# A change to a kernel

A Trainium2 kernel in raw Bass. Each change is traced through the code before it is run; then its result is given, and at the end why.

## The inputs

The reference program's inputs, by name, type and shape:

~~~text
x: float32 [16, 512, 64]
adj: float32 [16, 512, 512]
L1_gnn_W: float32 [64, 64]
L2_gnn_weight: float32 [4, 1, 64, 64]
L2_gnn_bias: float32 [1, 1, 64]
L3_gnn_weight: float32 [64, 64]
L3_gnn_bias: float32 [64]
~~~

## The kernel

This version passes the check below. Lines that stand in the diff are not repeated here, as marked.

~~~python
import concourse.bass as bass
from concourse import mybir
from contextlib import ExitStack
F32 = mybir.dt.float32
F32R = mybir.dt.float32r
BF16 = mybir.dt.bfloat16
ALU = mybir.AluOpType
ACT = mybir.ActivationFunctionType
AX = mybir.AxisListType
SLOTS = 4
EPS = 1e-5
MEAN, LINEAR, CHEB0, XT, CHEB1, CHEB2, CONV = range(7)
STAGES = 7
NORMS = {MEAN: 0, LINEAR: 1, CHEB2: 2, CONV: 3}
# ... lines 15 to 21 stand in the diff
    tiles = nodes // P
    jobs = SLOTS * tiles
    groups = graphs // SLOTS
    steps = STAGES * SLOTS
    wide = 2 * feat
    assert wide == P and graphs % SLOTS == 0
    a_view = adj.rearrange("b (t p) m -> b p t m", p=P)
    x_view = x.rearrange("b (t p) f -> b p t f", p=P)
    out_view = out.rearrange("b (t p) f -> b p t f", p=P)
    ctx = ExitStack()
    with ctx:
        def sb(name, shape, dt=F32):
            return ctx.enter_context(nc.sbuf_tensor(name, shape, dt))
        def sem(name):
            return ctx.enter_context(nc.semaphore(name))
        a_rows = [sb(f"a_rows{g}", [P, tiles, nodes]) for g in range(SLOTS)]
        at_hi = sb("at_hi", [P, 2, SLOTS, tiles, nodes], F32R)
        at_lo = sb("at_lo", [P, 2, SLOTS, tiles, nodes], F32R)
        centred = [sb(f"centred{g}", [P, tiles, feat]) for g in range(SLOTS)]
        xf = [sb(f"xf{g}", [P, tiles, feat]) for g in range(SLOTS)]
        xb = [sb(f"xb{g}", [P, tiles, feat]) for g in range(SLOTS)]
# ... lines 43 to 49 stand in the diff
        summed = sb("summed", [P, nodes], BF16)
        cols = SLOTS * tiles
        rowsum = sb("rowsum", [P, cols])
        clipped = sb("clipped", [P, cols])
        inv_deg = sb("inv_deg", [P, cols])
        inv_sum = sb("inv_sum", [P, cols])
        d = sb("d", [P, cols])
        inv_d = sb("inv_d", [P, cols])
        feat_sum = sb("feat_sum", [P, cols])
        variance = sb("variance", [P, cols])
        var_eps = sb("var_eps", [P, cols])
        rstd = sb("rstd", [P, cols])
        minus_half = sb("minus_half", [P, cols])
        eps = sb("eps", [P, cols])
        ident = sb("ident", [P, P])
        fold_m = {s: sb(f"fold_m{s}", [P, wide]) for s in OPERANDS}
        fold_v0 = sb("fold_v0", [P, wide])
        w1_rows = sb("w1_rows", [feat, wide])
        w2_sb = sb("w2_sb", [P, 4, feat])
        b2_sb = sb("b2_sb", [P, 1, feat])
        b3_sb = sb("b3_sb", [P, 1, feat])
        w_sum = sb("w_sum", [P, 8])
        w_tmp = sb("w_tmp", [P, 2, feat])
        pt = [ctx.enter_context(nc.psum_tensor(f"pt{r}", [P, nodes], F32)) for r in range(2)]
        turned = [ctx.enter_context(nc.psum_tensor(f"turned{r}", [P, nodes], F32)) for r in range(2)]
        folded = [ctx.enter_context(nc.psum_tensor(f"folded{g}", [P, tiles, wide], F32))
                  for g in range(SLOTS)]
        a_loaded = [sem(f"a_loaded{g}") for g in range(SLOTS)]
        x_loaded = [sem(f"x_loaded{g}") for g in range(SLOTS)]
        xf_free = [sem(f"xf_free{g}") for g in range(SLOTS)]
        weights_loaded = sem("weights_loaded")
        turned_done = sem("turned_done")
        product_done = sem("product_done")
        fold_done = sem("fold_done")
        w1_turned = sem("w1_turned")
        at_hi_done = sem("at_hi_done")
        rows_summed = sem("rows_summed")
        pt_copied = sem("pt_copied")
        squared = sem("squared")
        hi_done = sem("hi_done")
        at_lo_done = sem("at_lo_done")
        feat_summed = sem("feat_summed")
        centred_done = sem("centred_done")
        part_done = sem("part_done")
        y_done = sem("y_done")
        cheb_done = sem("cheb_done")
        variance_done = sem("variance_done")
        norm_done = sem("norm_done")
        dx_done = sem("dx_done")
# ... lines 99 to 104 stand in the diff
        var_done = sem("var_done")
        rstd_done = sem("rstd_done")
        biased_done = sem("biased_done")
        over_d_done = sem("over_d_done")
        d_done = sem("d_done")
        inv_d_done = sem("inv_d_done")
        def step_count(i, s, g):
            return i * steps + s * SLOTS + g + 1
        def norm_count(i, s, g):
            return i * (len(NORMS) * SLOTS) + NORMS[s] * SLOTS + g + 1
        def operand_count(i, s, g):
            return i * (len(OPERANDS) * SLOTS) + OPERANDS[s] * SLOTS + g + 1
        def part_count(i, s, g):
            return i * (len(PARTS) * SLOTS) + PARTS[s] * SLOTS + g + 1
        def cheb_count(i, s, g):
            return i * (2 * SLOTS) + (s == CHEB1) * SLOTS + g + 1
        def biased_count(i, s, g):
            return i * (2 * SLOTS) + (s == CHEB2) * SLOTS + g + 1
        def slot_count(i, g):
            return i * SLOTS + g + 1
        def job_count(i, job):
            return i * jobs + job + 1
        def cols_of(t, g):
# ... lines 128 to 142 stand in the diff
            def load_a(p, g):
                sp.dma_start(a_rows[g][:, :, :], a_view[p * SLOTS + g]).then_inc(a_loaded[g], 16)
            def load_x(p, g):
                sp.dma_start(centred[g][:, :, :], x_view[p * SLOTS + g]).then_inc(x_loaded[g], 16)
            def reload_a(p):
                for g in range(SLOTS):
                    sp.wait_ge(turned_done, job_count(p - 1, g * tiles + tiles - 1))
                    sp.wait_ge(rows_summed, job_count(p - 1, g * tiles + tiles - 1))
                    load_a(p, g)
            def reload_x(p):
                for g in range(SLOTS):
                    sp.wait_ge(y_done, norm_count(p - 1, MEAN, g))
                    load_x(p, g)
            def store(i):
                for g in range(SLOTS):
                    sp.wait_ge(norm_done, norm_count(i, CONV, g))
                    sp.dma_start(out_view[i * SLOTS + g], xf[g][:, :, :]).then_inc(xf_free[g], 16)
            for g in range(SLOTS):
                load_a(0, g)
                load_x(0, g)
            reload_a(1)
            with sp.Fori(0, groups - 2) as i:
                reload_x(i + 1)
                reload_a(i + 2)
                store(i)
            reload_x(groups - 1)
            store(groups - 2)
            store(groups - 1)
            for g in range(SLOTS):
                sp.wait_ge(xf_free[g], 16 * groups + 16)
        @block.tensor
        def _(pe):
            def turn(p, job):
# ... lines 176 to 182 stand in the diff
                                               a_rows[g][:, t, c * P:(c + 1) * P], ident[:, :])
# ... lines 184 to 190 stand in the diff
                    for u in range(tiles // 2):
                        last = nc.tensor.transpose(pt[r][:, u * P:(u + 1) * P],
                                                   x_over_d[g][:, 2 * u:2 * u + 2, :], ident[:, :])
                    last.then_inc(product_done, 1)
                    return
                if s == MEAN:
                    pe.wait_ge(at_lo_done, job_count(i, g * tiles + tiles - 1))
                pe.wait_ge(lo_done, operand_count(i, s, g))
                for c in range(tiles):
                    for a in (at_hi, at_lo):
                        last = nc.tensor.matmul(pt[r][:, :], operand[g][:, c, :], a[:, i % 2, g, c, :],
                                                start=(c == 0 and a is at_hi),
                                                stop=(c == tiles - 1 and a is at_lo))
                last.then_inc(product_done, 1)
# ... lines 205 to 210 stand in the diff
                        last = nc.tensor.matmul(folded[g][:, 2 * u:2 * u + 2, feat:wide],
                                                pt_sb[r][:, u * P:(u + 1) * P], fold_v0[:, :],
                                                start=False, stop=False, skip_group_check=True)
                    last.then_inc(fold_done, 1)
                    return
                for t in range(tiles):
                    last = nc.tensor.matmul(folded[g][:, t, :], pt_sb[r][:, t * P:(t + 1) * P],
                                            fold_m[s][:, :],
# ... lines 219 to 239 stand in the diff
        @block.scalar
        def _(act):
            act.dma_start(w1_rows[:, 0:feat], w1).then_inc(weights_loaded, 16)
            act.dma_start(w1_rows[:, feat:wide], w1).then_inc(weights_loaded, 16)
            for half in (0, feat):
                act.dma_start(w2_sb[half:half + feat, :, :],
                              w2.rearrange("k o c d -> c (k o) d")).then_inc(weights_loaded, 16)
                act.dma_start(fold_m[CONV][half:half + feat, 0:feat], w3).then_inc(weights_loaded, 16)
            act.dma_start(b2_sb[:, 0, :], b2[0, 0, :].partition_broadcast(P)).then_inc(weights_loaded, 16)
            act.dma_start(b3_sb[:, 0, :], b3.partition_broadcast(P)).then_inc(weights_loaded, 16)
            def turned_hi(p, job):
                g, c = job // tiles, job % tiles
                act.wait_ge(turned_done, job_count(p, job))
                nc.scalar.activation(at_hi[:, p % 2, g, c, :], turned[job % 2][:, :],
                                     ACT.Copy).then_inc(at_hi_done, 1)
            def sum_rows(p, job):
# ... lines 256 to 264 stand in the diff
                                     accum_out=rowsum[:, job:job + 1]).then_inc(rows_summed, 1)
# ... lines 266 to 278 stand in the diff
                if not isinstance(p, int):
                    act.wait_ge(product_done, step_count(p - 1, CONV, g))
                nc.scalar.activation(operand[g][:, :, 0:feat], centred[g][:, :, :],
                                     ACT.Copy).then_inc(hi_done, 1)
            def hi(i, s, g):
                if s == LINEAR:
                    act.wait_ge(dx_done, slot_count(i, g))
                    src = dx[g]
                elif s in (CHEB0, CHEB1):
                    act.wait_ge(cheb_done, cheb_count(i, s, g))
                    src = xf[g]
                else:
                    act.wait_ge(norm_done, norm_count(i, s, g))
# ... lines 292 to 323 stand in the diff
        @block.vector
        def _(dve):
            count = [0]
            def setup(ins):
                count[0] += 1
                ins.then_inc(setup_done, 1)
                dve.wait_ge(setup_done, count[0])
            def sum_feat(p, g):
                dve.wait_ge(x_loaded[g], 16 * p + 16)
                nc.vector.tensor_reduce(cols_of(feat_sum, g), centred[g][:, :, :], AX.X, ALU.add)\
                    .then_inc(feat_summed, 1)
            def centre(p, g):
                dve.wait_ge(feat_summed, slot_count(p, g))
                nc.vector.scalar_tensor_tensor(centred[g][:, :, :], by_row(feat_sum, g), -1.0 / feat,
                                               centred[g][:, :, :], ALU.mult, ALU.add)\
                    .then_inc(centred_done, 1)
            def lo_first(p, g):
                dve.wait_ge(hi_done, operand_count(p, MEAN, g))
                nc.vector.tensor_tensor(operand[g][:, :, feat:wide], centred[g][:, :, :],
                                        operand[g][:, :, 0:feat].bitcast(F32), ALU.subtract)\
                    .then_inc(lo_done, 1)
            def turned_lo(p, job):
                g, c = job // tiles, job % tiles
                dve.wait_ge(at_hi_done, job_count(p, job))
# ... lines 348 to 360 stand in the diff
                    dve.wait_ge(cheb_done, cheb_count(i, CHEB1, SLOTS - 1))
                elif s == CHEB1 or s == CHEB0 and g > 0:
                    dve.wait_ge(cheb_done, cheb_count(i, s, g) - 1)
                elif s in (MEAN, CHEB2) and g > 0:
# ... lines 365 to 371 stand in the diff
                elif s in (CHEB0, CHEB1):
                    factor = -1.0 if s == CHEB0 else -2.0
                    nc.vector.scalar_tensor_tensor(part[:, :, :], own, factor, by_row(inv_sum, g),
                                                   ALU.mult, ALU.mult).then_inc(part_done, 1)
                    dve.wait_ge(part_done, part_count(i, s, g))
                    if s == CHEB0:
                        dve.wait_ge(biased_done, biased_count(i, LINEAR, g))
                        dve.wait_ge(over_d_done, slot_count(i, g))
                    nc.vector.tensor_tensor(xf[g][:, :, :], part[:, :, :], dx[g][:, :, :], ALU.add)\
                        .then_inc(cheb_done, 1)
                    return
                elif s == CHEB2:
                    nc.vector.scalar_tensor_tensor(part[:, :, :], folded[g][:, :, feat:wide], -1.0,
                                                   by_row(d, g), ALU.mult, ALU.mult).then_inc(part_done, 1)
                    residual = xb[g]
                elif s == LINEAR:
                    residual = xf[g]
                else:
                    dve.wait_ge(biased_done, biased_count(i, CHEB2, g))
                    residual = xb[g]
# ... lines 392 to 398 stand in the diff
                nc.vector.tensor_reduce(cols_of(variance, g), square[:, :, :], AX.X, ALU.add)\
                    .then_inc(variance_done, 1)
            def normalise(i, s, g):
# ... lines 402 to 412 stand in the diff
                dve.wait_ge(hi_done, operand_count(i, FEEDS[s], g))
                src = dx[g] if s == LINEAR else xf[g]
                nc.vector.tensor_tensor(operand[g][:, :, feat:wide], src[:, :, :],
                                        operand[g][:, :, 0:feat].bitcast(F32), ALU.subtract)\
                    .then_inc(lo_done, 1)
            for g in range(SLOTS):
                nc.vector.memset(xf[g][:, 0, 0:1], 0.0).then_inc(xf_free[g], 16)
            setup(nc.vector.memset(minus_half[:, :], -0.5))
            setup(nc.vector.memset(eps[:, :], EPS))
# ... lines 422 to 441 stand in the diff
            nc.vector.tensor_reduce(w_sum[:, 6:7], b2_sb[:, 0, :], AX.X, ALU.add)
            setup(nc.vector.tensor_reduce(w_sum[:, 7:8], b3_sb[:, 0, :], AX.X, ALU.add))
            setup(nc.vector.scalar_tensor_tensor(w2_sb[:, :, :], w_sum[:, 0:4].unsqueeze(2).broadcast_to([P, 4, feat]),
                                                 -1.0 / feat, w2_sb[:, :, :], ALU.mult, ALU.add))
            for n, w in enumerate((w1_t, w3_c, b2_sb[:, 0, :], b3_sb[:, 0, :])):
                setup(nc.vector.scalar_tensor_tensor(w, w_sum[:, 4 + n:5 + n].broadcast_to([P, feat]),
                                                     -1.0 / feat, w, ALU.mult, ALU.add))
            w_k = [w2_sb[:, k, :] for k in range(4)]
            v1, v2, v3 = (fold_m[s][:, feat:wide] for s in (CHEB0, CHEB1, CHEB2))
            setup(nc.vector.tensor_scalar(v3, w_k[3], 2.0, None, ALU.mult))
            setup(nc.vector.scalar_tensor_tensor(v2, w_k[3], 2.0, w_k[2], ALU.mult, ALU.add))
            setup(nc.vector.tensor_scalar(v2, v2, 2.0, None, ALU.mult))
            setup(nc.vector.scalar_tensor_tensor(w_tmp[:, 0, :], w_k[3], 3.0, w_k[1], ALU.mult, ALU.add))
            setup(nc.vector.scalar_tensor_tensor(v1, w_k[2], 2.0, w_tmp[:, 0, :], ALU.mult, ALU.add))
            setup(nc.vector.tensor_tensor(w_tmp[:, 0, :], w_k[0], w_k[1], ALU.add))
            setup(nc.vector.tensor_tensor(w_tmp[:, 1, :], w_k[2], w_k[3], ALU.add))
            for h in range(2):
                rows = slice(h * feat, (h + 1) * feat)
                ins = nc.vector.scalar_tensor_tensor(fold_v0[rows, rows], w_tmp[rows, 0, :], -1.0,
# ... lines 461 to 498 stand in the diff
        @block.gpsimd
        def _(pool):
            nc.gpsimd.memset(ident[:, :], 0.0).then_inc(ident_started, 1)
# ... lines 502 to 514 stand in the diff
                                        ALU.add).then_inc(var_done, 1)
                pool.wait_ge(var_done, norm_count(i, s, g))
                nc.gpsimd.tensor_tensor(cols_of(rstd, g), cols_of(var_eps, g), cols_of(minus_half, g),
                                        ALU.pow).then_inc(rstd_done, 1)
            def add_bias(i, s, g):
                bias = b2_sb if s == LINEAR else b3_sb
                pool.wait_ge(norm_done, norm_count(i, s, g))
                nc.gpsimd.tensor_tensor(xb[g][:, :, :], xf[g][:, :, :], bias[:, :, :].broadcast_to([P, tiles, feat]),
# ... lines 523 to 546 stand in the diff
_INS = ['x', 'adj', 'L1_gnn_W', 'L2_gnn_weight', 'L2_gnn_bias', 'L3_gnn_weight', 'L3_gnn_bias']
_OUTS = [((16, 512, 64), 'float32')]
def kernel(**inputs):
    import numpy as _np
    import concourse.bacc as _bacc
    from concourse import mybir as _mybir
    from concourse.bass_utils import run_bass_kernel_spmd as _run
    nc = _bacc.Bacc("TRN2", target_bir_lowering=False, num_devices=1)
    arrays, args = {}, []
    for name in _INS:
        a = _np.ascontiguousarray(inputs[name])
        arrays[f"in_{name}_dram"] = a
        args.append(nc.dram_tensor(f"in_{name}_dram", a.shape, _mybir.dt.from_np(a.dtype), kind="ExternalInput").ap())
    for i, (shape, dtype) in enumerate(_OUTS):
        dt = _mybir.dt.from_np(_np.dtype(dtype))
        args.append(nc.dram_tensor(f"out_{i}_dram", shape, dt, kind="ExternalOutput").ap())
    resnorm_kernel(nc, *args)
    r = _run(nc, [arrays], core_ids=[0])
    got = tuple(r.results[0][f"out_{i}_dram"] for i in range(len(_OUTS)))
    return got[0]
~~~

## The check

Each version is built for the chip and then run in the instruction-level simulator with its race detector on. The run must end, and the outputs must be finite and agree with the reference within bounds. A version can fail by a data race, a semaphore race, a deadlock, NaN or inf, wrong values, a read of memory that it has not written, or a refusal by the build. The simulator fills memory that was never written with NaN and refuses most reads of bytes that still belong to an earlier tile.

## Change 1, to the kernel above

~~~diff
--- before.py
+++ after.py
@@ -15,7 +15,7 @@
 OPERANDS = {MEAN: 0, LINEAR: 1, CHEB0: 2, CHEB1: 3, CHEB2: 4, CONV: 5}
 FEEDS = {MEAN: LINEAR, LINEAR: CHEB0, CHEB0: CHEB1, CHEB1: CHEB2, CHEB2: CONV}
 PARTS = {MEAN: 0, CHEB0: 1, CHEB1: 2, CHEB2: 3}
-JOB_STAGES = (MEAN, LINEAR, CHEB0, CHEB1)
+JOB_STAGES = (LINEAR, CHEB0, XT, CHEB1)
 def resnorm_kernel(nc, x, adj, w1, w2, b2, w3, b3, out):
     graphs, nodes, feat = x.shape
     P = 128
@@ -43,7 +43,7 @@
         x_over_d = [sb(f"x_over_d{g}", [P, tiles, feat]) for g in range(SLOTS)]
         dx = [sb(f"dx{g}", [P, tiles, feat]) for g in range(SLOTS)]
         operand = [sb(f"operand{g}", [P, tiles, wide], F32R) for g in range(SLOTS)]
-        y = [sb(f"y{r}", [P, tiles, feat]) for r in range(2)]
+        y = [sb(f"y{g}", [P, tiles, feat]) for g in range(SLOTS)]
         part = sb("part", [P, tiles, feat])
         square = sb("square", [P, tiles, feat])
         pt_sb = [sb(f"pt_sb{r}", [P, nodes]) for r in range(2)]
@@ -99,6 +99,7 @@
         lo_done = sem("lo_done")
         clip_done = sem("clip_done")
         stats_done = sem("stats_done")
+        eyes_done = sem("eyes_done")
         setup_done = sem("setup_done")
         ident_started = sem("ident_started")
         ident_done = sem("ident_done")
@@ -128,15 +129,15 @@
             return t[:, g * tiles:(g + 1) * tiles]
         def by_row(t, g):
             return cols_of(t, g).unsqueeze(2).broadcast_to([P, tiles, feat])
-        def stage_slot(n):
-            return n // SLOTS, n % SLOTS
-        def job_at(n):
-            s, g = stage_slot(n)
-            if s not in JOB_STAGES:
+        def steps_of(i, last_group):
+            own = [(i, s, g) for s in range(LINEAR, STAGES) for g in range(SLOTS)]
+            return own if last_group else own + [(i + 1, MEAN, g) for g in range(SLOTS)]
+        def job_at(s, g, last_group):
+            if last_group or s not in JOB_STAGES:
                 return None
             return JOB_STAGES.index(s) * SLOTS + g
-        EYE_V = {CHEB0: 0, CHEB1: 1, CHEB2: 2}
-        SETUP_STEPS = 25
+        EYES = (MEAN, CHEB0, CHEB1, CHEB2)
+        SETUP_STEPS = 21
         block = ctx.enter_context(nc.Block())
         @block.sync
         def _(sp):
@@ -176,7 +177,7 @@
                 g, c = job // tiles, job % tiles
                 if c == 0:
                     pe.wait_ge(a_loaded[g], 16 * p + 16)
-                if not (isinstance(p, int) and p == 0 and job < 2):
+                if not isinstance(p, int) or job >= 2:
                     pe.wait_ge(at_lo_done, job_count(p, job) - 2)
                 for t in range(tiles):
                     last = nc.tensor.transpose(turned[job % 2][:, t * P:(t + 1) * P],
@@ -184,7 +185,7 @@
                 last.then_inc(turned_done, 1)
             def product(i, s, g):
                 r = g % 2
-                if s != MEAN or g >= 2:
+                if not isinstance(i, int) or s != MEAN or g >= 2:
                     pe.wait_ge(pt_copied, step_count(i, s, g) - 2)
                 if s == XT:
                     pe.wait_ge(over_d_done, slot_count(i, g))
@@ -205,6 +206,8 @@
             def fold(i, s, g):
                 r = g % 2
                 pe.wait_ge(pt_copied, step_count(i, s, g))
+                if (s, g) == (LINEAR, 0):
+                    pe.wait_ge(setup_done, SETUP_STEPS)
                 if s == XT:
                     pe.wait_ge(part_done, part_count(i, CHEB0, g))
                     for u in range(tiles // 2):
@@ -219,21 +222,36 @@
                                             start=(t == 0 and s not in (CHEB1, CHEB2)),
                                             stop=(t == tiles - 1), skip_group_check=True)
                 last.then_inc(fold_done, 1)
+            def turn_slot(g):
+                for c in range(tiles):
+                    turn(0, g * tiles + c)
             pe.wait_ge(ident_done, 1)
+            turn_slot(0)
+            turn_slot(1)
+            product(0, MEAN, 0)
+            turn_slot(2)
+            pe.wait_ge(eyes_done, len(EYES))
+            fold(0, MEAN, 0)
+            product(0, MEAN, 1)
+            turn_slot(3)
+            fold(0, MEAN, 1)
+            product(0, MEAN, 2)
             pe.wait_ge(weights_loaded, 16 * 8)
-            nc.tensor.transpose(pt[0][:, 0:feat], w1_rows[:, :], ident[0:feat, 0:feat]).then_inc(w1_turned, 1)
-            for job in range(jobs):
-                turn(0, job)
-            pe.wait_ge(setup_done, SETUP_STEPS)
+            pe.wait_ge(at_lo_done, jobs)
+            nc.tensor.transpose(turned[0][:, 0:feat], w1_rows[:, :], ident[0:feat, 0:feat]).then_inc(w1_turned, 1)
+            fold(0, MEAN, 2)
+            product(0, MEAN, 3)
             def group(i, last_group):
-                for n in range(steps):
-                    s, g = stage_slot(n)
-                    product(i, s, g)
-                    if job_at(n) is not None and not last_group:
-                        turn(i + 1, job_at(n))
-                    if n > 0:
-                        fold(i, *stage_slot(n - 1))
-                fold(i, *stage_slot(steps - 1))
+                before = (i, MEAN, SLOTS - 1)
+                for step in steps_of(i, last_group):
+                    product(*step)
+                    job = job_at(*step[1:], last_group)
+                    if job is not None:
+                        turn(i + 1, job)
+                    fold(*before)
+                    before = step
+                if last_group:
+                    fold(*before)
             with pe.Fori(0, groups - 1) as i:
                 group(i, False)
             group(groups - 1, True)
@@ -256,9 +274,9 @@
                 g, t = job // tiles, job % tiles
                 if t == 0:
                     act.wait_ge(a_loaded[g], 16 * p + 16)
-                if g == 0 and t == 0:
-                    act.wait_ge(stats_done, p)
-                    act.wait_ge(inv_d_done, p)
+                if g == 0 and t == 0 and not isinstance(p, int):
+                    act.wait_ge(stats_done, p * SLOTS)
+                    act.wait_ge(inv_d_done, p * SLOTS)
                 if not (isinstance(p, int) and p == 0 and job == 0):
                     act.wait_ge(rows_summed, job_count(p, job) - 1)
                 nc.scalar.activation(summed[:, :], a_rows[g][:, t, :], ACT.Copy,
@@ -266,13 +284,13 @@
             def copy_pt(i, s, g):
                 r = g % 2
                 act.wait_ge(product_done, step_count(i, s, g))
-                if s != MEAN or g >= 2:
+                if not isinstance(i, int) or s != MEAN or g >= 2:
                     act.wait_ge(fold_done, step_count(i, s, g) - 2)
                 n = nodes if s != XT else tiles // 2 * P
                 nc.scalar.activation(pt_sb[r][:, 0:n], pt[r][:, 0:n], ACT.Copy).then_inc(pt_copied, 1)
             def square_y(i, s, g):
                 act.wait_ge(y_done, norm_count(i, s, g))
-                nc.scalar.activation(square[:, :, :], y[g % 2][:, :, :], ACT.Square,
+                nc.scalar.activation(square[:, :, :], y[g][:, :, :], ACT.Square,
                                      scale=feat ** -0.5).then_inc(squared, 1)
             def hi_first(p, g):
                 act.wait_ge(centred_done, slot_count(p, g))
@@ -292,32 +310,56 @@
                     src = xf[g]
                 act.wait_ge(product_done, step_count(i, s, g))
                 nc.scalar.activation(operand[g][:, :, 0:feat], src[:, :, :], ACT.Copy).then_inc(hi_done, 1)
-            for g in range(SLOTS):
+            def hi_slot(g):
                 hi_first(0, g)
-            for job in range(jobs):
-                turned_hi(0, job)
-                sum_rows(0, job)
+                for c in range(tiles):
+                    turned_hi(0, g * tiles + c)
+            def sum_slot(g):
+                for t in range(tiles):
+                    sum_rows(0, g * tiles + t)
+            hi_slot(0)
+            sum_slot(0)
+            hi_slot(1)
+            copy_pt(0, MEAN, 0)
+            sum_slot(1)
+            hi_slot(2)
+            square_y(0, MEAN, 0)
+            copy_pt(0, MEAN, 1)
+            sum_slot(2)
+            hi_slot(3)
+            square_y(0, MEAN, 1)
+            hi(0, MEAN, 0)
+            copy_pt(0, MEAN, 2)
+            sum_slot(3)
+            square_y(0, MEAN, 2)
+            hi(0, MEAN, 1)
+            copy_pt(0, MEAN, 3)
+            square_y(0, MEAN, 3)
+            hi(0, MEAN, 2)
             def group(i, last_group):
+                steps_now = steps_of(i, last_group)
                 def incoming(n):
-                    copy_pt(i, *stage_slot(n))
-                    if job_at(n) is not None and not last_group:
-                        turned_hi(i + 1, job_at(n))
+                    copy_pt(*steps_now[n])
+                    job = job_at(*steps_now[n][1:], last_group)
+                    if job is not None:
+                        turned_hi(i + 1, job)
                 incoming(0)
                 incoming(1)
-                for n in range(steps):
-                    s, g = stage_slot(n)
-                    if n > 0:
-                        before = stage_slot(n - 1)
-                        if before[0] in FEEDS:
-                            hi(i, *before)
+                before = (i, MEAN, SLOTS - 1)
+                for n, step in enumerate(steps_now):
+                    _, s, g = step
                     if s in NORMS:
-                        square_y(i, s, g)
+                        square_y(*step)
+                    if before[1] in FEEDS:
+                        hi(*before)
                     if s == CONV and not last_group:
                         hi_first(i + 1, g)
-                    if job_at(n) is not None and not last_group:
-                        sum_rows(i + 1, job_at(n))
-                    if n + 2 < steps:
+                    job = job_at(s, g, last_group)
+                    if job is not None:
+                        sum_rows(i + 1, job)
+                    if n + 2 < len(steps_now):
                         incoming(n + 2)
+                    before = step
             with act.Fori(0, groups - 1) as i:
                 group(i, False)
             group(groups - 1, True)
@@ -348,13 +390,13 @@
                 nc.vector.tensor_tensor(at_lo[:, p % 2, g, c, :], turned[job % 2][:, :],
                                         at_hi[:, p % 2, g, c, :].bitcast(F32), ALU.subtract)\
                     .then_inc(at_lo_done, 1)
-            def clip(p):
-                dve.wait_ge(rows_summed, job_count(p, jobs - 1))
-                nc.vector.tensor_scalar(clipped[:, :], rowsum[:, :], 1.0, None, ALU.max).then_inc(clip_done, 1)
-            def invert(p):
-                dve.wait_ge(clip_done, p + 1)
-                nc.vector.reciprocal(inv_deg[:, :], clipped[:, :])
-                nc.vector.reciprocal(inv_sum[:, :], rowsum[:, :]).then_inc(stats_done, 1)
+            def invert(p, g):
+                dve.wait_ge(rows_summed, job_count(p, g * tiles + tiles - 1))
+                nc.vector.tensor_scalar(cols_of(clipped, g), cols_of(rowsum, g), 1.0, None, ALU.max)\
+                    .then_inc(clip_done, 1)
+                nc.vector.reciprocal(cols_of(inv_sum, g), cols_of(rowsum, g))
+                dve.wait_ge(clip_done, slot_count(p, g))
+                nc.vector.reciprocal(cols_of(inv_deg, g), cols_of(clipped, g)).then_inc(stats_done, 1)
             def read_fold(i, s, g):
                 own = folded[g][:, :, 0:feat]
                 if (s, g) == (CHEB2, 0):
@@ -365,7 +407,7 @@
                     dve.wait_ge(y_done, norm_count(i, s, g) - 1)
                 dve.wait_ge(fold_done, step_count(i, s, g))
                 if s == MEAN:
-                    dve.wait_ge(stats_done, i + 1)
+                    dve.wait_ge(stats_done, slot_count(i, g))
                     nc.vector.tensor_tensor(part[:, :, :], own, by_row(inv_deg, g), ALU.mult)\
                         .then_inc(part_done, 1)
                     residual = centred[g]
@@ -392,7 +434,7 @@
                 if s in (MEAN, CHEB2):
                     dve.wait_ge(part_done, part_count(i, s, g))
                     own = part[:, :, :]
-                nc.vector.tensor_tensor(y[g % 2][:, :, :], own, residual[:, :, :], ALU.add)\
+                nc.vector.tensor_tensor(y[g][:, :, :], own, residual[:, :, :], ALU.add)\
                     .then_inc(y_done, 1)
             def sum_squares(i, s, g):
                 dve.wait_ge(squared, norm_count(i, s, g))
@@ -402,11 +444,11 @@
                 dve.wait_ge(rstd_done, norm_count(i, s, g))
                 if s == MEAN:
                     dve.wait_ge(xf_free[g], 16 * i + 16)
-                nc.vector.tensor_tensor(xf[g][:, :, :], y[g % 2][:, :, :], by_row(rstd, g), ALU.mult)\
+                nc.vector.tensor_tensor(xf[g][:, :, :], y[g][:, :, :], by_row(rstd, g), ALU.mult)\
                     .then_inc(norm_done, 1)
                 if s == LINEAR:
                     dve.wait_ge(norm_done, norm_count(i, s, g))
-                    dve.wait_ge(d_done, i + 1)
+                    dve.wait_ge(d_done, slot_count(i, g))
                     nc.vector.tensor_tensor(dx[g][:, :, :], xf[g][:, :, :], by_row(d, g), ALU.mult)\
                         .then_inc(dx_done, 1)
             def lo(i, s, g):
@@ -422,20 +464,36 @@
             for s in (MEAN, LINEAR, CONV):
                 setup(nc.vector.memset(fold_m[s][:, feat:wide], 0.0))
             setup(nc.vector.memset(fold_v0[:, :], 0.0))
-            for g in range(SLOTS):
+            dve.wait_ge(ident_done, 1)
+            for s in EYES:
+                nc.vector.tensor_tensor(fold_m[s][:, 0:feat], ident[:, 0:feat], ident[:, feat:wide],
+                                        ALU.add).then_inc(eyes_done, 1)
+            def take_slot(g):
                 sum_feat(0, g)
                 centre(0, g)
-            for g in range(SLOTS):
                 lo_first(0, g)
-            dve.wait_ge(ident_done, 1)
-            for s in (MEAN, CHEB0, CHEB1, CHEB2):
-                setup(nc.vector.tensor_tensor(fold_m[s][:, 0:feat], ident[:, 0:feat], ident[:, feat:wide],
-                                              ALU.add))
+                for c in range(tiles):
+                    turned_lo(0, g * tiles + c)
+                invert(0, g)
+            take_slot(0)
+            take_slot(1)
+            take_slot(2)
+            read_fold(0, MEAN, 0)
+            sum_squares(0, MEAN, 0)
+            take_slot(3)
+            read_fold(0, MEAN, 1)
+            normalise(0, MEAN, 0)
+            sum_squares(0, MEAN, 1)
+            lo(0, MEAN, 0)
+            read_fold(0, MEAN, 2)
+            normalise(0, MEAN, 1)
+            sum_squares(0, MEAN, 2)
+            lo(0, MEAN, 1)
             dve.wait_ge(weights_loaded, 16 * 8)
             dve.wait_ge(w1_turned, 1)
             w1_t = fold_m[LINEAR][:, 0:feat]
             w3_c = fold_m[CONV][:, 0:feat]
-            setup(nc.vector.tensor_copy(w1_t, pt[0][:, 0:feat]))
+            setup(nc.vector.tensor_copy(w1_t, turned[0][:, 0:feat]))
             nc.vector.tensor_reduce(w_sum[:, 0:4], w2_sb[:, :, :], AX.X, ALU.add)
             nc.vector.tensor_reduce(w_sum[:, 4:5], w1_t, AX.X, ALU.add)
             nc.vector.tensor_reduce(w_sum[:, 5:6], w3_c, AX.X, ALU.add)
@@ -461,38 +519,40 @@
                                                      w_tmp[rows, 1, :], ALU.mult, ALU.subtract)
             setup(ins)
             assert count[0] == SETUP_STEPS, count[0]
-            for job in range(jobs):
-                turned_lo(0, job)
-            clip(0)
-            invert(0)
+            read_fold(0, MEAN, 3)
+            normalise(0, MEAN, 2)
+            sum_squares(0, MEAN, 3)
+            lo(0, MEAN, 2)
             def group(i, last_group):
+                steps_now = steps_of(i, last_group)
                 def split_job(n):
-                    if n < steps and job_at(n) is not None and not last_group:
-                        turned_lo(i + 1, job_at(n))
+                    if n < len(steps_now):
+                        job = job_at(*steps_now[n][1:], last_group)
+                        if job is not None:
+                            turned_lo(i + 1, job)
                 split_job(0)
-                for n in range(steps):
-                    s, g = stage_slot(n)
-                    before = stage_slot(n - 1) if n > 0 else (None, None)
-                    if before[0] in NORMS:
-                        normalise(i, *before)
+                before = (i, MEAN, SLOTS - 1)
+                for n, step in enumerate(steps_now):
+                    _, s, g = step
                     if s != XT:
-                        read_fold(i, s, g)
-                    if before[0] in FEEDS:
-                        lo(i, *before)
-                    if s == CONV and not last_group and g > 0:
-                        lo_first(i + 1, g - 1)
+                        read_fold(*step)
+                    if before[1] in NORMS:
+                        normalise(*before)
+                    if s in NORMS:
+                        sum_squares(*step)
+                    if before[1] in FEEDS:
+                        lo(*before)
+                    if before[1] == CONV and not last_group:
+                        lo_first(i + 1, before[2])
                     split_job(n + 1)
-                    if s in NORMS:
-                        sum_squares(i, s, g)
                     if s == CHEB2 and not last_group:
                         sum_feat(i + 1, g)
                         centre(i + 1, g)
-                    if (s, g) == (CONV, 0) and not last_group:
-                        clip(i + 1)
-                        invert(i + 1)
-                normalise(i, CONV, SLOTS - 1)
-                if not last_group:
-                    lo_first(i + 1, SLOTS - 1)
+                    if s == CONV and not last_group:
+                        invert(i + 1, g)
+                    before = step
+                if last_group:
+                    normalise(*before)
             with dve.Fori(0, groups - 1) as i:
                 group(i, False)
             group(groups - 1, True)
@@ -502,13 +562,15 @@
             pool.wait_ge(ident_started, 1)
             nc.gpsimd.affine_select(out=ident[:, :], in_=ident[:, :], compare_op=ALU.not_equal, fill=1.0,
                                     base=0, pattern=[[-1, P]], channel_multiplier=1).then_inc(ident_done, 1)
-            def root(p):
-                pool.wait_ge(rows_summed, job_count(p, jobs - 1))
-                if not isinstance(p, int) or p:
-                    pool.wait_ge(part_done, p * (len(PARTS) * SLOTS))
-                nc.gpsimd.tensor_tensor(d[:, :], rowsum[:, :], minus_half[:, :], ALU.pow).then_inc(d_done, 1)
-                pool.wait_ge(d_done, p + 1)
-                nc.gpsimd.tensor_tensor(inv_d[:, :], rowsum[:, :], d[:, :], ALU.mult).then_inc(inv_d_done, 1)
+            def root(p, g):
+                pool.wait_ge(rows_summed, job_count(p, g * tiles + tiles - 1))
+                if not isinstance(p, int):
+                    pool.wait_ge(part_done, part_count(p - 1, CHEB2, g))
+                nc.gpsimd.tensor_tensor(cols_of(d, g), cols_of(rowsum, g), cols_of(minus_half, g),
+                                        ALU.pow).then_inc(d_done, 1)
+                pool.wait_ge(d_done, slot_count(p, g))
+                nc.gpsimd.tensor_tensor(cols_of(inv_d, g), cols_of(rowsum, g), cols_of(d, g),
+                                        ALU.mult).then_inc(inv_d_done, 1)
             def root_var(i, s, g):
                 pool.wait_ge(variance_done, norm_count(i, s, g))
                 nc.gpsimd.tensor_tensor(cols_of(var_eps, g), cols_of(variance, g), cols_of(eps, g),
@@ -523,24 +585,31 @@
                                         ALU.add).then_inc(biased_done, 1)
             def over_d(i, g):
                 pool.wait_ge(norm_done, norm_count(i, LINEAR, g))
-                pool.wait_ge(inv_d_done, i + 1)
+                pool.wait_ge(inv_d_done, slot_count(i, g))
                 nc.gpsimd.tensor_tensor(x_over_d[g][:, :, :], xf[g][:, :, :], by_row(inv_d, g), ALU.mult)\
                     .then_inc(over_d_done, 1)
-            pool.wait_ge(setup_done, SETUP_STEPS)
-            root(0)
+            pool.wait_ge(setup_done, 2)
+            root(0, 0)
+            root(0, 1)
+            root_var(0, MEAN, 0)
+            root(0, 2)
+            root_var(0, MEAN, 1)
+            root_var(0, MEAN, 2)
+            root(0, 3)
+            root_var(0, MEAN, 3)
             def group(i, last_group):
-                for n in range(steps):
-                    s, g = stage_slot(n)
-                    before = stage_slot(n - 1) if n > 0 else (None, None)
-                    if before[0] == LINEAR:
-                        over_d(i, before[1])
-                        add_bias(i, *before)
-                    if before[0] == CHEB2:
-                        add_bias(i, *before)
+                before = (i, MEAN, SLOTS - 1)
+                for step in steps_of(i, last_group):
+                    _, s, g = step
+                    if before[1] == LINEAR:
+                        over_d(i, before[2])
+                    if before[1] in (LINEAR, CHEB2):
+                        add_bias(*before)
                     if s in NORMS:
-                        root_var(i, s, g)
-                    if (s, g) == (CONV, 0) and not last_group:
-                        root(i + 1)
+                        root_var(*step)
+                    if s == CONV and not last_group:
+                        root(i + 1, g)
+                    before = step
             with pool.Fori(0, groups - 1) as i:
                 group(i, False)
             group(groups - 1, True)
~~~

### Trace

1. The hunks, in order.
- `JOB_STAGES` becomes LINEAR, CHEB0, XT, CHEB1.
- `y` goes from 2 buffers to 4.
- New semaphore `eyes_done`.
- `steps_of` and `job_at` replace `stage_slot`. A group now runs LINEAR to CONV and then the next group's MEAN. `SETUP_STEPS` goes from 25 to 21.
- PE: guards now use `isinstance`, `fold` gains a `setup_done` wait, the prologue interleaves slots, and w1 is turned into `turned[0]` instead of `pt[0]`.
- ACT: guards, `y[g]`, the interleaved prologue `hi_slot`/`sum_slot`/`square_y`/`copy_pt`, and a new group order.
- DVE: `clip` plus `invert` become per-slot `invert(p, g)`. `stats_done` and `d_done` count slots. `take_slot` is new, and so is the group order.
- Pool: `root(p, g)` per slot, `inv_d_done` per slot, an interleaved prologue.

2. Space. With nodes=512, feat=64, tiles=4, the bytes per partition are: `a_rows` 32768, `at_hi` and `at_lo` 131072, `centred`/`xf`/`xb`/`x_over_d`/`dx` 20480, `operand` 8192, `y` 4096, `part` and `square` 2048, `pt_sb` 4096, `summed` 1024, twelve column tensors 768, `ident` 512, six `fold_m` 3072, `fold_v0` 512, `w1_rows` 512, `w2_sb` 1024, biases 512, `w_sum` 32, `w_tmp` 512. The sum is 211232. The Trainium skill's SBUF page gives about 208 KiB usable. About 1,600 bytes remain, so it fits. PSUM holds 2 + 2 + 4 = 8 banks, unchanged.

3. `SETUP_STEPS`. Two memsets, three `fold_m` memsets and `fold_v0` make 6. The w1 copy makes 7, the `w_sum` reduce 8, the `w2_sb` centring 9, the four-way loop 13. v3, v2, v2, tmp, v1, tmp, tmp and the `fold_v0` halves add 8, giving 21. The assert holds. Pool's `wait_ge(setup_done, 2)` covers `minus_half` and `eps`, the first two, each waited for in turn.

4. Is `fold_m[MEAN]` complete at `fold(0, MEAN, 0)`? Its right half is zeroed under `setup`, whose wait precedes the eyes on DVE. PE waits `eyes_done >= 4`, which only all four increments can meet. Closed by `pe.wait_ge(eyes_done, len(EYES))`.

5. Counter order of `hi_done` in the prologue. ACT issues `hi_first` for slots 0 to 3 (1 to 4), and `hi(0, MEAN, 0)` comes after `hi_slot(3)`, giving 5, which equals `operand_count(0, LINEAR, 0)` = 4+0+1. DVE places `lo(0, MEAN, 0)` after `take_slot(3)` in the same way. The numbering agrees.

6. Prologue, slot 0. PE turns jobs 0 and 1 freely; job 2 waits `at_lo_done >= 1`. DVE runs `take_slot(0)`: sum, centre, then `lo_first` waits `hi_done >= 1`. ACT's `hi_slot(0)` supplies it after `centred_done >= 1`, then runs `turned_hi` on jobs 0 to 3. DVE's `turned_lo` follows. `invert(0, 0)` waits `rows_summed >= job_count(0, 3)` = 4; ACT's next call is `sum_slot(0)`, which supplies 4. Slot 0 finishes.

7. Slot 1. ACT runs `hi_slot(1)`, then `copy_pt(0, MEAN, 0)` waiting `product_done >= 1`. PE issues `product(0, MEAN, 0)` after `turn_slot(1)`, needing `at_lo_done >= 4` and `lo_done >= 1`; both exist. ACT then runs `sum_slot(1)`, `rows_summed` reaches 8, and DVE's `invert(0, 1)` waiting for 8 passes.

8. Slot 2. DVE runs `take_slot(2)`. Its `lo_first` and `turned_lo` for jobs 8 to 11 are met by ACT's `hi_slot(2)` and PE's `turn_slot(2)`. Its last call is `invert(0, 2)`, which opens with `dve.wait_ge(rows_summed, job_count(p, g * tiles + tiles - 1))` = `job_count(0, 11)` = 12.

Who raises `rows_summed` from 8 to 12? Only `sum_rows` on ACT, through `sum_slot(2)`. The ACT order after `hi_slot(2)` is `square_y(0, MEAN, 0)`, `copy_pt(0, MEAN, 1)`, `sum_slot(2)`.

9. Can `square_y(0, MEAN, 0)` pass? It begins `act.wait_ge(y_done, norm_count(i, s, g))`, with `norm_count(0, MEAN, 0)` = 1. The only increment of `y_done` is the last instruction of `read_fold` on DVE. The first such call is `read_fold(0, MEAN, 0)`, which stands after the third `take_slot`. So DVE waits for `rows_summed` 12 before it can issue the y write, and ACT waits for `y_done` 1 before it can issue the row sums that bring 12. Each wait sits on its engine's own in-order stream, so neither later instruction can slip ahead. Neither value has another source.

10. Does any other engine release it? PE folds (MEAN, 0) once `pt_copied >= 1` and multiplies (MEAN, 1) with `at_lo_done >= 8`. It then enters `turn_slot(3)`: jobs 12 and 13 pass with `at_lo_done` 11 and 12, and job 14 needs 13, which DVE never reaches. Pool finishes `root(0, 0)` and `root(0, 1)`, then stands at `root_var(0, MEAN, 0)` for `variance_done >= 1`. SP reloads `a_rows[0]` and `a_rows[1]`, then waits for slot 2's `rows_summed` of 12. Nobody outside the pair supplies either value.

11. Could a race be met before the stop? `turned[0]` and `turned[1]` are rewritten only after `at_lo_done` for the job two back, and each `turned_lo` follows `at_hi_done`, so ACT and DVE do not read one bank together. SP's reload of `a_rows[0]` waits for both `turned_done` 4 and `rows_summed` 4. `invert` reads columns 0 to 3 while ACT writes columns 4 onward. Its second reciprocal waits `clip_done`. Pool's `root(0, 0)` writes `d` and `inv_d` columns nobody has read yet, and `inv_d` waits on `d_done`. No unordered pair appears in this stretch.

12. Remaining places. The w1 transpose into `turned[0]` waits `at_lo_done >= jobs`, so all 16 readers are finished; the four `y` buffers also remove the reuse pressure that moving `normalise` after `read_fold` would create. Neither is reached.

13. Weighing. The ACT/DVE cycle at slot 2 holds on every schedule, because both waits are fixed in program order and their values are exact. Space, setup count and the early orderings close. The forecast is a hang in the prologue: DVE at `rows_summed >= 12`, ACT at `y_done >= 1`.

Verdict before the run: it deadlocks (chance of passing: 2 in 100).

### Result

The version deadlocked.

~~~text
DeadlockException: Deadlock detected!
simulate(): machine quiescent with 54 timeline(s) still parked — deadlock:
  core 0 I-1703: parked on SemWait { wait: SyncWait { sync_type: semaphore, id: 126, ant_name: Some("y_done"), wait_mode: sem_ge_imm, wait_value: Some(1), wait_reg: None }, receive_overhead_ns: 8 }
  core 0 I-2509: parked on SemWait { wait: SyncWait { sync_type: semaphore, id: 118, ant_name: Some("rows_summed"), wait_mode: sem_ge_imm, wait_value: Some(12), wait_reg: None }, receive_overhead_ns: 7 }
  core 0 I-341: parked on SemWait { wait: SyncWait { sync_type: semaphore, id: 122, ant_name: Some("at_lo_done"), wait_mode: sem_ge_imm, wait_value: Some(13), wait_reg: None }, receive_overhead_ns: 29 }
[cut]
~~~

## Trying a fix

Steps 8 and 9 hold: I-1703's `y_done` 1 is `square_y(0, MEAN, 0)`, I-2509's `rows_summed` 12 is `invert(0, 2)`. Slot 3 repeats the slip through `square_y(0, MEAN, 1)`. Separately, `turn(1, 0)` may overwrite `turned[0]` before `w1_t` copies it.

~~~diff
--- before.py
+++ after.py
@@ -242,4 +242,5 @@
             fold(0, MEAN, 2)
             product(0, MEAN, 3)
+            pe.wait_ge(setup_done, SETUP_STEPS)
             def group(i, last_group):
                 before = (i, MEAN, SLOTS - 1)
@@ -324,12 +325,12 @@
             sum_slot(1)
             hi_slot(2)
+            sum_slot(2)
             square_y(0, MEAN, 0)
             copy_pt(0, MEAN, 1)
-            sum_slot(2)
             hi_slot(3)
+            sum_slot(3)
             square_y(0, MEAN, 1)
             hi(0, MEAN, 0)
             copy_pt(0, MEAN, 2)
-            sum_slot(3)
             square_y(0, MEAN, 2)
             hi(0, MEAN, 1)
~~~

Both row sums now precede the squares that need `read_fold`, so `invert(0, 2)` and `invert(0, 3)` get 12 and 16. The added PE wait orders `turn(1, 0)` after the `w1_t` copy; DVE reaches setup 21 needing PE only through `fold(0, MEAN, 2)`, so no cycle appears. Counts and space stay unchanged. The remaining risk is an unordered access in the reordered groups, whose left-out lines cannot be checked. Chance of passing: 82 in 100.

The patched version passed the check.

The run confirms that moving the two `sum_slot` calls on ACT cures the cycle; the patched version was not run on a chip. No run tested the added PE wait alone. It asks for 21 where 7, the `w1_t` copy, would protect `turned[0]`, and it stands before the groups, so `product(0, LINEAR, 0)`, `turn(1, 0)` and all that follows on PE wait for the whole setup; only what PE issues up to `product(0, MEAN, 3)` can overlap it. The `setup_done` wait in `fold` is now redundant. The remark above about left-out lines is wrong: every marked stretch stands in the diff of change 1, so the reordered groups can be read in full.

## Why change 1 failed

The deciding rule is in the code: each engine meets its waits in program order, and neither value has another source. Before the change, ACT ran all the first group's `sum_rows` before any square, and DVE ran `clip` and `invert` before any fold was read. A chip would hang as well, by that order; the Trainium skill's hang page lists an unsatisfiable set of semaphore waits as a cause.

The second fault, found by reading and not shown by a run of its own, breaks the rule that PE may overwrite a PSUM tile only after its last reader. `turn(1, 0)` asks for `at_lo_done` at `job_count(1, 0) - 2` = 15, which says nothing of the `w1_t` copy; `setup_done` 21 came only in the later `fold(0, LINEAR, 0)`. Before the change, w1 went to `pt[0]`, and PE waited for the whole setup before its first product.

The trace in hindsight. The forecast of the hang was right, and steps 8 to 10 decided it. The space sum of 211232 bytes and the setup count of 21 recount correctly. The trace stopped at slot 2 and did not name the like cycle at slot 3, where `invert(0, 3)` waits for 16. Step 12 checked that the earlier readers of `turned[0]` had finished before w1 was turned into it, but not that the w1 copy was finished before `turn(1, 0)` wrote there again. The first run settled nothing about those later accesses; the patched version reaches them and passes.

To carry over. When a prologue is interleaved by slot across in-order engines, write out for each wait which call on the other engine raises that value, and check that no earlier wait in that engine's order depends on a call behind the first wait. Repeat this for every slot, since the last slot can hide a second cycle. When a buffer is borrowed for setup, check its next writer as well as its last reader.
